# Graph attention layer followed by an iterated feed-forward block

A Trainium2 kernel in raw Bass, and a series of changes to it. Each change is traced through the code, then its result is given.

`prepare` loads the edge lists and node features, normalises and projects the nodes, and writes each node's projected features with attention logits to `haug` and logits alone to `adz`. `attend` walks the padded edges in 124 steps of 13 columns: gpsimd gathers source rows into a ring of four `G` slots, the scalar and vector engines form weights and run a segmented running sum, and sync stores each slot to `sums`. `scan_ffn` gathers each node's last sum, adds the node's own share, and then runs 30 iterations of a normalised feed-forward update over chunks of two tiles. Every engine has its own instruction stream, and explicit semaphores order transfers, slot reuse and PSUM banks. Loops are partly written out in Python and partly `Fori`, with wait values computed from the turn index.

## The inputs

The reference program's inputs, by name, type and shape:

~~~text
x: float32 [6250, 256]
src: int32 [206250]
dst: int32 [206250]
L0_gnn_W: float32 [256, 256]
L0_gnn_att_src: float32 [4, 64]
L0_gnn_att_dst: float32 [4, 64]
L0_gnn_bias: float32 [256]
L0_ffn_ln_w: float32 [256]
L0_ffn_ln_b: float32 [256]
L0_ffn_W: float32 [256, 256]
L0_ffn_b: float32 [256]
~~~

## The kernel

This version passes the check below. Parts that the changes do not touch are left out, as marked.

~~~python
import concourse.bass as bass
from concourse import mybir
from contextlib import ExitStack
F32 = mybir.dt.float32
I32 = mybir.dt.int32
U32 = mybir.dt.uint32
BF16 = mybir.dt.bfloat16
ALU = mybir.AluOpType
ACT = mybir.ActivationFunctionType
AX = mybir.AxisListType
N, C, H, HID = 6250, 256, 4, 64
E_IN = 206250
P = 128
NT = -(-N // P)
NX = NT + NT % 2
NODES = P * NT
FULL = N // NT
REST = N - FULL * NT
assert FULL == P - 1
HR = HID + 1
SUMS = H * HR
ROW = SUMS + H
T = 13
STEPS = 124
CW = T * STEPS
EPAD = P * CW
E_LAST = E_IN - (P - 1) * CW
assert 0 < E_LAST <= CW
R = 4
TURNS = STEPS // R
assert TURNS * R == STEPS
L = T + 1
SB = 403
NSB = EPAD // SB
assert NSB * SB == EPAD and NSB == 4 * P and CW == 4 * SB
NS = NT + 1
SQ = 10
assert NS % SQ == 0
QT = 7
NQ = NT // QT
assert NQ * QT == NT
NEG = -1.0e30
SLOPE = 0.2
EPS = 1e-5
PAD_DST = 8191
ITERS = 30
CH = 2
NC = NX // CH
U = 5
assert NC % U == 0 and CH == 2
HS = 100.0
class Chain:
    def __init__(self, eng, sem):
        self.eng, self.sem, self.base, self.n, self.reg = eng, sem, 0, 0, 0
    def add(self, ins):
        self.n += 1
        return ins.then_inc(self.sem, 1)
    def mark(self):
        return self.base + self.n
    def wait(self, mark=None):
        self.eng.wait_ge(self.sem, self.reg + (self.mark() if mark is None else mark))
def turns(eng, count, body, chain=None, written=1):
    for i in range(written):
        start = chain.n if chain else 0
        body(i)
    if chain:
        per = chain.n - start
        chain.base, chain.n = chain.base + chain.n, 0
    with eng.Fori(written, count) as i:
        if chain:
            chain.reg = (i - written) * per
        body(i)
    if chain:
        assert chain.n == per
        chain.base, chain.n, chain.reg = chain.base + per * (count - written), 0, 0
def back(i, u, lag, ring):
    turns_back = (max(lag - u, 0) + ring - 1) // ring
    if isinstance(i, int) and i < turns_back:
        return None
    return i - turns_back, u - lag + turns_back * ring
def schedule(stages, ring):
    def body(i):
        for u in range(ring):
            for stage, lag in stages:
                at = back(i, u, lag, ring)
                if at:
                    stage(*at)
    return body
def drain(stages, ring, steps):
    for extra in range(max(lag for _, lag in stages)):
        for stage, lag in stages:
            if lag > extra:
                k = steps + extra - lag
                stage(k // ring, k % ring)
def part_tiles(b):
    return b * QT, NX if b == NQ - 1 else (b + 1) * QT
def wait_count(eng, sem, count):
    if isinstance(count, int) and count <= 0:
        return
    eng.wait_ge(sem, count)
def node_rows(ap, b):
    t0, t1 = b * QT, (b + 1) * QT
    whole = ap[0:FULL * NT, :].rearrange("(p i) c -> p i c", i=NT)[:, t0:t1, :]
    n = min(max(REST - t0, 0), QT)
    rest = ap[FULL * NT + t0:FULL * NT + t0 + n, :].rearrange("(a i) c -> a i c", a=1) if n else None
    return t0, t1, whole, rest, n
def build(nc, x, src, dst, gW, att_src, att_dst, gbias, ln_w, ln_b, fW, fb, out):
    dram = dict(
        srcp=nc.dram_tensor("srcp", (EPAD,), U32).ap(),
        dstp=nc.dram_tensor("dstp", (NSB, SB), I32).ap(),
        haug=nc.dram_tensor("haug", (NODES, ROW), F32).ap(),
        adn=nc.dram_tensor("adn", (NODES, 2 * H), F32).ap(),
        adz=nc.dram_tensor("adz", (EPAD + NODES, H), F32).ap(),
        sums=nc.dram_tensor("sums", (EPAD + 1, ROW), F32).ap(),
    )
    with ExitStack() as ctx:
        sb = lambda name, shape, dt=F32: ctx.enter_context(nc.sbuf_tensor(name, shape, dt))
        sem = lambda name: ctx.enter_context(nc.semaphore(name))
        res = dict(
            ident=sb("ident", [P, P]),
            ones=sb("ones", [P, P]),
            X=sb("X", [P, NX, C]),
            half_neg=sb("half_neg", [P, NX]),
            bst=sb("bst", [P, NX, 6]),
            mv=sb("mv", [P, NX, 2]),
            ve=sb("ve", [P, NX]),
            rstd=sb("rstd", [P, NX]),
            nmr=sb("nmr", [P, NX]),
            adsum=sb("adsum", [P, NT, 2 * H]),
            eself=sb("eself", [P, NT, H]),
            end_idx=sb("end_idx", [P, NT], U32),
            e1_idx=sb("e1_idx", [P, 1], U32),
            maskneg=sb("maskneg", [P, P]),
            tail=sb("tail", [P, ROW]),
            WT=sb("WT", [P, 2, C]),
            b100=sb("b100", [P, C]),
        )
        with ExitStack() as mid:
            sbm = lambda name, shape, dt=F32: mid.enter_context(nc.sbuf_tensor(name, shape, dt))
            res |= dict(KEEP=sbm("KEEP", [P, CW]), ZC=sbm("ZC", [P, CW]), AD=sbm("AD", [P, H, CW]))
            prepare(nc, sem, res, dram, x, src, dst, gW, att_src, att_dst, gbias, ln_w, ln_b, fW, fb)
            attend(nc, sem, res, dram)
        scan_ffn(nc, sem, res, dram, out)
def prepare(nc, sem, res, dram, x, src, dst, gW, att_src, att_dst, gbias, ln_w, ln_b, fW, fb):
# ... lines 145 to 147 left out
    KEEP, ZC, AD = res["KEEP"], res["ZC"], res["AD"]
    srcp, dstp, haug, adn, adz, sums = (dram[n] for n in ("srcp", "dstp", "haug", "adn", "adz", "sums"))
    RL = 6
    WID = ROW + 2 * H
    ZR = (EPAD + NODES) // P
    assert ZR * P == EPAD + NODES
    with ExitStack() as ctx:
        sb = lambda name, shape, dt=F32: ctx.enter_context(nc.sbuf_tensor(name, shape, dt))
        pb = lambda name: ctx.enter_context(nc.psum_tensor(name, [P, 512], F32))
        D = sb("D", [P, CW], I32)
# ... lines 158 to 176 left out
        JB = 4
# ... lines 178 to 182 left out
        LR = sb("LR", [P, RL, SB], I32)
# ... lines 184 to 188 left out
        W = sb("W", [P, 2, C])
# ... lines 190 to 210 left out
        s_in = sem("s_in")
        s_d = sem("s_d")
        s_x = [sem(f"s_x{b}") for b in range(NQ)]
        s_dpad = sem("s_dpad")
        s_pads = sem("s_pads")
# ... lines 216 to 218 left out
        s_dstp = sem("s_dstp")
        s_misc = sem("s_misc")
        s_lastd = sem("s_lastd")
        s_lastbc = sem("s_lastbc")
        s_cidx = sem("s_cidx")
        s_lr = [sem(f"s_lr{i}") for i in range(RL)]
        s_cnt1 = sem("s_cnt1")
        s_cnt2 = sem("s_cnt2")
        s_begin = sem("s_begin")
        s_adz0 = sem("s_adz0")
        s_scat = sem("s_scat")
        s_adn = sem("s_adn")
        s_ad0 = sem("s_ad0")
        s_raw = sem("s_raw")
        s_fill = sem("s_fill")
        s_stats = sem("s_stats")
        s_rstd = sem("s_rstd")
# ... lines 236 to 238 left out
        s_h = sem("s_h")
        s_hrow = sem("s_hrow")
        s_adsum = sem("s_adsum")
        s_hst = [sem(f"s_hst{i}") for i in range(2)]
        s_wf = sem("s_wf")
        s_wt = sem("s_wt")
        s_dprep = sem("s_dprep")
        s_pprep = sem("s_pprep")
        with nc.Block() as block:
            @block.sync
            def _(sp):
                sp.wait_ge(s_dpad, 1)
                sp.dma_start(D[0:P - 1, :], dst[0:(P - 1) * CW].rearrange("(p c) -> p c", c=CW)).then_inc(s_d, 16)
                sp.dma_start(D[P - 1:P, 0:E_LAST], dst[(P - 1) * CW:E_IN].rearrange("(a c) -> a c", a=1)).then_inc(s_d, 16)
                sp.wait_ge(s_d, 32)
                sp.dma_start(dstp.rearrange("(p b) c -> p (b c)", p=P), D[:, :]).then_inc(s_dstp, 16)
                sp.wait_ge(s_xpad, 1)
                for b in range(NQ):
                    t0, t1, whole, rest, n = node_rows(x, b)
                    sp.dma_start(X[0:FULL, t0:t1, :], whole).then_inc(s_x[b], 16)
                    if n:
                        sp.dma_start(X[FULL:P, t0:t0 + n, :], rest).then_inc(s_x[b], 16)
                sp.wait_ge(s_zero, 1)
                for q in range(4):
                    sp.dma_start(adz.rearrange("(p c) h -> p (c h)", p=P)[:, q * ZR:(q + 1) * ZR],
                                 raw[:, 0:ZR // 4 + 1, :].rearrange("p c h -> p (c h)")[:, 0:ZR]).then_inc(s_adz0, 16)
                sp.wait_ge(s_pads, 1)
                sp.dma_start(srcp[0:E_IN].rearrange("(p c) -> p c", c=1650), src.rearrange("(p c) -> p c", c=1650)).then_inc(s_misc, 16)
                sp.dma_start(srcp[E_IN:EPAD].rearrange("(a c) -> a c", a=1), pads[:, :]).then_inc(s_misc, 16)
                sp.dma_start(sums[EPAD:EPAD + 1, :], nullrow[:, :]).then_inc(s_misc, 16)
                for b in range(NQ):
                    sp.wait_ge(s_hrow, (b + 1) * QT)
                    sp.dma_start(haug.rearrange("(p i) c -> p i c", i=NT)[:, b * QT:(b + 1) * QT, :],
                                 hrow[:, b % 2, :, :]).then_inc(s_hst[b % 2], 16)
                sp.wait_ge(s_adsum, NT)
                sp.dma_start(adn.rearrange("(p i) c -> p i c", i=NT), adsum[:, :, :]).then_inc(s_adn, 16)
                sp.wait_ge(s_scat, 16 * NT)
                sp.dma_start(raw[:, :, :], adz[0:EPAD, :].rearrange("(p c) h -> p c h", c=CW)).then_inc(s_raw, 16)
                sp.wait_ge(s_hst[0], 16 * ((NQ + 1) // 2))
                sp.wait_ge(s_hst[1], 16 * (NQ // 2))
                sp.wait_ge(s_misc, 16 * 3)
            @block.scalar
            def _(act):
                act.dma_start(W[:, :, :], gW.rearrange("(k p) n -> p k n", p=P)).then_inc(s_in, 16)
                act.dma_start(attb[:, 0, :], att_src.rearrange("h f -> (h f)").partition_broadcast(P)).then_inc(s_in, 16)
                act.dma_start(attb[:, 1, :], att_dst.rearrange("h f -> (h f)").partition_broadcast(P)).then_inc(s_in, 16)
                act.dma_start(gbb[:, :], gbias.partition_broadcast(P)).then_inc(s_in, 16)
                act.dma_start(fWs[:, :, :], fW.rearrange("(k p) n -> p k n", p=P)).then_inc(s_in, 16)
                act.dma_start(lnwb[:, :], ln_w.partition_broadcast(P)).then_inc(s_in, 16)
                act.dma_start(lnbb[:, :], ln_b.partition_broadcast(P)).then_inc(s_in, 16)
                with nc.allow_non_contiguous_dma(reason="a bias as a column"):
                    act.dma_start(fbc[:, :], fb.rearrange("(k p) -> p k", p=P)).then_inc(s_in, 16)
                def normalise(t):
                    if t >= 2:
                        act.wait_ge(s_xt, t - 1)
                    act.wait_ge(s_rstd, t + 1)
                    nc.scalar.activation(xn[:, t % 2, :], X[:, t, :], ACT.Identity,
                                         scale=rstd[:, t:t + 1], bias=nmr[:, t:t + 1]).then_inc(s_xn, 1)
                def copy_x(t):
                    act.wait_ge(s_xt, t + 1)
                    if t >= 2:
                        act.wait_ge(s_h, t - 1)
                    nc.scalar.activation(xT[:, t % 2, :, :], ps_xt[t % 2][:, 0:C].rearrange("p (k n) -> p k n", k=2),
                                         ACT.Copy).then_inc(s_xtc, 1)
                def copy_logits(t):
                    act.wait_ge(s_hrow, t + 1)
                    nc.scalar.activation(adsum[:, t, :], ps_h[t % 2][:, ROW:WID], ACT.Copy).then_inc(s_adsum, 1)
                for t in range(NT + 2):
                    if t < NT:
                        normalise(t)
                    if 1 <= t < NT + 1:
                        copy_x(t - 1)
                    if t >= 2:
                        copy_logits(t - 2)
            @block.gpsimd
            def _(pool):
                ch = Chain(pool, s_pprep)
                g = nc.gpsimd
                g.memset(D[96:P, E_LAST:CW], PAD_DST).then_inc(s_dpad, 1)
                pool.wait_ge(s_dpad, 1)
                g.iota(iota_i[:, :], pattern=[[1, P]], base=0, channel_multiplier=0)
                g.iota(part_i[:, :], pattern=[[0, 1]], base=0, channel_multiplier=1)
                g.iota(nid_i[:, :], pattern=[[1, NS]], base=0, channel_multiplier=NT)
                g.memset(ones[:, :], 1.0).then_inc(s_iota, 1)
                g.memset(pads[:, :], 0)
                ch.add(g.memset(nullrow[:, :], 0.0))
                ch.wait()
                g.memset(nullrow[:, SUMS:ROW], NEG).then_inc(s_pads, 1)
                ch.add(g.memset(half_neg[:, :], -0.5))
                def find_rows(q):
                    pool.wait_ge(s_cidx, q + 1)
                    if q == 0:
                        pool.wait_ge(s_dstp, 16)
                    for i in range(q * SQ, (q + 1) * SQ):
                        if i >= RL:
                            pool.wait_ge(s_cnt2, i - RL + 1)
                        pool.indirect_dma_start(out=LR[:, i % RL, :], out_offset=None, in_=dstp[:, :],
                                                in_offset=bass.IndirectOffsetOnAxis(ap=cidx[:, i:i + 1], axis=0),
                                                ).then_inc(s_lr[i % RL], 16)
                def roots(b):
                    t0, t1 = b * QT, (b + 1) * QT
                    pool.wait_ge(s_stats, b + 1)
                    ch.wait()
                    ch.add(g.tensor_tensor(rstd[:, t0:t1], ve[:, t0:t1], half_neg[:, t0:t1], ALU.pow))
                    ch.wait()
                    ch.add(g.tensor_tensor(nmr[:, t0:t1], rstd[:, t0:t1], mv[:, t0:t1, 0], ALU.mult))
                    ch.wait()
                    g.tensor_scalar(nmr[:, t0:t1], nmr[:, t0:t1], -1.0, None, ALU.mult).then_inc(s_rstd, t1 - t0)
                find_rows(0)
                roots(0)
                roots(1)
                find_rows(1)
                roots(2)
                roots(3)
                find_rows(2)
                roots(4)
                roots(5)
                find_rows(3)
                roots(6)
                find_rows(4)
                pool.wait_ge(s_adz0, 16 * 4)
                pool.wait_ge(s_begin, 1)
                for t in range(NT):
                    pool.wait_ge(s_adsum, t + 1)
                    pool.indirect_dma_start(out=adz[:, :], out_offset=bass.IndirectOffsetOnAxis(ap=begin_idx[:, t:t + 1], axis=0),
                                            in_=adsum[:, t, 0:H], in_offset=None).then_inc(s_scat, 16)
                pool.wait_ge(s_adn, 16)
                pool.indirect_dma_start(out=ad0[:, :], out_offset=None, in_=adn[:, :],
                                        in_offset=bass.IndirectOffsetOnAxis(ap=first_idx[:, 0:1], axis=0)).then_inc(s_ad0, 16)
            @block.vector
            def _(dve):
                ch = Chain(dve, s_dprep)
                v = nc.vector
                v.memset(X[96:P, REST:NX, :], 0.0)
                v.memset(X[0:96, NT:NX, :], 0.0).then_inc(s_xpad, 1)
                v.memset(raw[:, 0:ZR // 4 + 1, :], 0.0).then_inc(s_zero, 1)
                ch.add(v.memset(W2[:, :, :], 0.0))
                dve.wait_ge(s_iota, 1)
                v.tensor_copy(iota_k[:, :], iota_i[:, :])
                v.tensor_copy(nid[:, :], nid_i[:, :])
                ch.add(v.tensor_copy(part[:, :], part_i[:, :]))
                ch.wait()
                v.tensor_scalar(ident[:, :], iota_k[:, :], part[:, :], None, ALU.is_equal)
                ch.add(v.tensor_scalar(tri[:, :], iota_k[:, :], part[:, :], None, ALU.is_lt))
                dve.wait_ge(s_d, 32)
                v.tensor_copy(first[:, :], D[:, 0:1])
                ch.add(v.tensor_copy(lasts[:, :], D[:, SB - 1:CW:SB]))
                ch.wait()
                for j in range(4):
                    last = v.tensor_scalar(lastd[:, j, :], ident[:, :], lasts[:, j:j + 1], None, ALU.mult)
                last.then_inc(s_lastd, 1)
                v.tensor_copy(first_idx[:, :], first[:, :])
# ... lines 391 to 399 left out
                def count_edges(q):
                    for i in range(q * SQ, (q + 1) * SQ):
                        dve.wait_ge(s_lr[i % RL], 16 * (i // RL + 1))
                        if i >= JB:
                            dve.wait_ge(s_cnt2, i - JB + 1)
                        v.tensor_scalar(junk2[:, i % JB, :], LR[:, i % RL, :], nid[:, i:i + 1], 0.0, ALU.is_lt, ALU.add,
                                        accum_out=cnt2[:, i:i + 1]).then_inc(s_cnt2, 1)
                def stats(b):
                    t0, t1 = b * QT, (b + 1) * QT
                    dve.wait_ge(s_x[b], 32 if t0 < REST else 16)
                    for t in range(t0, t1):
                        last = v.bn_stats(bst[:, t, :], X[:, t, :])
                    ch.add(last)
                    ch.wait()
                    for t in range(t0, t1):
                        last = v.bn_aggr(mv[:, t, :], bst[:, t, :])
                    ch.add(last)
                    ch.wait()
                    v.tensor_scalar(ve[:, t0:t1], mv[:, t0:t1, 1], EPS, None, ALU.add).then_inc(s_stats, 1)
                def rows(t):
                    b = t // QT
                    dve.wait_ge(s_h, t + 1)
                    if b >= 2 and t % QT == 0:
                        dve.wait_ge(s_hst[b % 2], 16 * (b // 2))
                    v.tensor_tensor(hrow[:, b % 2, t % QT, :], ps_h[t % 2][:, 0:ROW], brow[:, :], ALU.add).then_inc(s_hrow, 1)
                count_blocks(0)
                stats(0)
# ... lines 427 to 532 left out
            def _(pe):
                mm = nc.tensor.matmul
                pe.wait_ge(s_lastd, 1)
                pe.wait_ge(s_iota, 1)
                mm(ps_last[:, :], ones[:, :], lastd[:, :, :].rearrange("p j q -> p (j q)"), start=True, stop=True).then_inc(s_lastbc, 1)
                def transposes(t):
                    pe.wait_ge(s_xn, t + 1)
                    if t >= 2:
                        pe.wait_ge(s_xtc, t - 1)
                    for k in range(2):
                        last = nc.tensor.transpose(ps_xt[t % 2][:, k * P:(k + 1) * P], xn[:, t % 2, k * P:(k + 1) * P], ident[:, :])
                    last.then_inc(s_xt, 1)
                def project(t):
                    pe.wait_ge(s_xtc, t + 1)
                    if t >= 2:
                        pe.wait_ge(s_adsum, t - 1)
                    for k in range(2):
                        last = mm(ps_h[t % 2][:, 0:WID], xT[:, t % 2, k, :], W2[:, k, :], start=(k == 0), stop=(k == 1))
                    last.then_inc(s_h, 1)
                pe.wait_ge(s_wf, 1)
                for t in range(NT + 1):
                    if t < NT:
                        transposes(t)
                    if t:
                        project(t - 1)
                pe.wait_ge(s_wf, 2)
                for a in range(2):
                    for k in range(2):
                        nc.tensor.transpose(ps_wt[a][:, k * P:(k + 1) * P], fWr[:, k, a * P:(a + 1) * P], ident[:, :])
                for k in range(2):
                    last = mm(ps_b[:, k * P:(k + 1) * P], ones[:, :], bdiag[:, k, :], start=True, stop=True)
                last.then_inc(s_wt, 1)
def attend(nc, sem, res, dram):
    KEEP, ZC, AD, tail = res["KEEP"], res["ZC"], res["AD"], res["tail"]
    srcp, haug, sums = dram["srcp"], dram["haug"], dram["sums"]
    with ExitStack() as ctx:
        sb = lambda name, shape, dt=F32: ctx.enter_context(nc.sbuf_tensor(name, shape, dt))
        pb = lambda name: ctx.enter_context(nc.psum_tensor(name, [P, 512], F32))
        idx = sb("idx", [P, R, T], U32)
        G = sb("G", [P, R, T, ROW])
# ... lines 573 to 579 left out
        decay = sb("decay", [P, R, H])
        carried = sb("carried", [P, 2, SUMS])
        MB = 6
        LEAD = 4
        ps_m = [pb(f"ps_m{i}") for i in range(MB)]
        ps_w = [pb(f"ps_w{i}") for i in range(2)]
        s_g = [sem(f"s_g{u}") for u in range(R)]
        s_idx = [sem(f"s_idx{u}") for u in range(R)]
        s_st = [sem(f"s_st{u}") for u in range(R)]
        s_init = sem("s_init")
        s_keep = sem("s_keep")
        s_el = sem("s_el")
        s_w = sem("s_w")
        s_max = sem("s_max")
        s_carried = sem("s_carried")
        s_sums = sem("s_sums")
        s_datt = sem("s_datt")
        s_tail = sem("s_tail")
        def by_head(ap):
            return ap.rearrange("p (h l) -> p h l", l=L)
        with nc.Block() as block:
            @block.sync
            def _(sp):
                def load_idx(i, u):
                    wait_count(sp, s_g[u], i * (16 * T))
                    sp.nop(nofuse=True)
                    sp.dma_start(idx[:, u, :], srcp.rearrange("(p c) -> p c", c=CW)[:, bass.ds((i * R + u) * T, T)]).then_inc(s_idx[u], 16)
                def store(i, u):
                    k = i * R + u
                    if isinstance(k, int) and k == STEPS - 1:
                        sp.wait_ge(s_max, STEPS)
                        sp.wait_ge(s_sums, STEPS)
                    else:
                        sp.wait_ge(s_carried, k + 2)
                    sp.nop(nofuse=True)
                    sp.dma_start(sums[0:EPAD, :].rearrange("(p c) f -> p c f", c=CW)[:, bass.ds(k * T, T), :],
                                 G[:, u, :, :]).then_inc(s_st[u], 16)
                with nc.allow_non_contiguous_dma(reason="a step's indices of each partition"):
                    stages = [(load_idx, 0), (store, R)]
                    turns(sp, TURNS, schedule(stages, R), written=2)
                    drain(stages, R, STEPS)
                for u in range(R):
                    sp.wait_ge(s_st[u], TURNS * 16)
            @block.gpsimd
            def _(pool):
                def gather(i):
                    for u in range(R):
                        wait_count(pool, s_st[u], i * 16)
                        pool.wait_ge(s_idx[u], (i + 1) * 16)
                        pool.nop(nofuse=True)
                        for t in range(T):
                            pool.indirect_dma_start(
                                out=G[:, u, t, :], out_offset=None, in_=haug[:, :],
                                in_offset=bass.IndirectOffsetOnAxis(ap=idx[:, u, t:t + 1], axis=0),
                            ).then_inc(s_g[u], 16)
                turns(pool, TURNS, gather)
            @block.scalar
            def _(act):
                def bounds(i, u):
                    k = i * R + u
                    wait_count(act, s_sums, k + 1 - R)
                    act.nop(nofuse=True)
                    nc.scalar.activation(by_head(reset[:, u, 0:H * L])[:, :, 1:L],
                                         ZC[:, bass.ds(k * T, T)].unsqueeze(1).to_broadcast([P, H, T]), ACT.Copy)
                    nc.scalar.activation(keep[:, u, :], KEEP[:, bass.ds(k * T, T)], ACT.Copy).then_inc(s_keep, 1)
                def weights(i, u):
                    act.wait_ge(s_el, i * R + (u + 1))
                    nc.scalar.activation(by_head(lz[:, (u + 1) % R, :])[:, :, 0:1], by_head(bm[:, u, :])[:, :, T:L], ACT.Copy)
                    nc.scalar.activation(ps_w[u % 2][:, 0:H * L], el[:, u, :], ACT.Exp).then_inc(s_w, 1)
                    nc.scalar.activation(decay[:, u, :].unsqueeze(2), by_head(el[:, u, :])[:, :, 0:1], ACT.Exp)
                    nc.scalar.activation(G[:, u, :, SUMS:ROW], by_head(bm[:, u, :])[:, :, 1:L].rearrange("p h t -> p t h"),
                                         ACT.Copy).then_inc(s_max, 1)
                def carry(i, u):
                    k = i * R + u
                    if isinstance(k, int) and k == 0:
                        return
                    act.wait_ge(s_sums, k)
                    act.wait_ge(s_max, k + 1)
                    for h in range(H):
                        last = nc.scalar.activation(carried[:, u % 2, h * HR:(h + 1) * HR], G[:, (u - 1) % R, T - 1, h * HR:(h + 1) * HR],
                                                    ACT.Copy, scale=decay[:, u, h:h + 1])
                    last.then_inc(s_carried, 1)
                act.wait_ge(s_init, 1)
                stages = [(bounds, 0), (weights, 1), (carry, 1)]
                turns(act, TURNS, schedule(stages, R), written=2)
                drain(stages, R, STEPS)
                act.wait_ge(s_sums, STEPS)
                nc.scalar.activation(tail[:, :], G[:, R - 1, T - 1, :], ACT.Copy).then_inc(s_tail, 1)
            @block.vector
            def _(dve):
                ch = Chain(dve, s_datt)
                v = nc.vector
                v.memset(carried[:, 0, :], 0.0).then_inc(s_carried, 1)
                v.memset(reset[:, :, :], NEG)
                v.memset(lz[:, 0, :], NEG).then_inc(s_init, 1)
                dve.wait_ge(s_init, 1)
                def logit_sum(i, u):
                    k = i * R + u
                    dve.wait_ge(s_g[u], (i + 1) * (16 * T))
                    dve.nop(nofuse=True)
                    ch.add(v.tensor_tensor(z[:, u, :, :], G[:, u, :, SUMS:ROW].rearrange("p t h -> p h t"),
                                           AD[:, :, bass.ds(k * T, T)], ALU.add))
                    at["z"] = ch.mark()
                def logit_leaky(i, u):
                    ch.wait(at["z"])
# ... lines 685 to 699 left out
                def below_max(i, u):
                    ch.wait(at["bm"])
                    v.tensor_tensor(el[:, u, :], lz[:, u, :], bm[:, u, :], ALU.subtract).then_inc(s_el, 1)
                def message(t):
                    def one(i, u):
                        if t == 0:
                            dve.wait_ge(s_w, i * R + (u + 1))
                        elif t == LEAD - 1:
                            wait_count(dve, s_sums, i * R + u)
                        w = by_head(ps_w[u % 2][:, 0:H * L])[:, :, 1 + t:2 + t].to_broadcast([P, H, HR])
                        ch.add(v.tensor_tensor(ps_m[(u * T + t) % MB][:, 0:SUMS].rearrange("p (h f) -> p h f", h=H),
                                               G[:, u, t, 0:SUMS].rearrange("p (h f) -> p h f", h=H), w, ALU.mult))
                        at["m", t] = ch.mark()
                    return one
                def add(t):
                    def one(i, u):
                        k = i * R + u
                        if t == 0:
                            dve.wait_ge(s_carried, k + 1)
                            ch.wait(at["m", 0])
                            before = carried[:, u % 2, :]
                        else:
                            ch.wait(max(at["m", t], at["s", t - 1]))
                            before = G[:, u, t - 1, 0:SUMS]
                        ins = v.scalar_tensor_tensor(out=G[:, u, t, 0:SUMS], in0=before, scalar=keep[:, u, t:t + 1],
                                                     in1=ps_m[(u * T + t) % MB][:, 0:SUMS], op0=ALU.mult, op1=ALU.add)
                        if t == T - 1:
                            ins.then_inc(s_sums, 1)
                        else:
                            ch.add(ins)
                            at["s", t] = ch.mark()
                    return one
                at = {}
                logits = {3: logit_sum, 4: logit_leaky, 5: max_forward, 6: max_backward, 7: below_max}
                stages = [(message(t), 1) for t in range(LEAD)]
                for t in range(T):
                    stages.append((add(t), 1))
                    if t + LEAD < T:
                        stages.append((message(t + LEAD), 1))
                    if t in logits:
                        stages.append((logits[t], 0))
                turns(dve, TURNS, schedule(stages, R), ch, written=2)
                drain(stages, R, STEPS)
def scan_ffn(nc, sem, res, dram, out):
    ident, ones, mv, rstd, nmr, ve, bst, half_neg = (res[n] for n in ("ident", "ones", "mv", "rstd", "nmr", "ve", "bst", "half_neg"))
    X, WT, b100, tail, maskneg = res["X"], res["WT"], res["b100"], res["tail"], res["maskneg"]
    eself, end_idx, e1_idx = res["eself"], res["end_idx"], res["e1_idx"]
    haug, sums = dram["haug"], dram["sums"]
    with ExitStack() as ctx:
        sb = lambda name, shape, dt=F32: ctx.enter_context(nc.sbuf_tensor(name, shape, dt))
        pb = lambda name: ctx.enter_context(nc.psum_tensor(name, [P, 512], F32))
# ... lines 751 to 762 left out
        S = sb("S", [P, 2, QT, ROW])
# ... lines 764 to 778 left out
        XB = [0, 1, 2, 0, 1]
        XD = [2, 2, 5, 3, 3]
# ... lines 781 to 811 left out
        s_fin = sem("s_fin")
        s_out = sem("s_out")
        TURNS_F = NC // U
        ALL = ITERS * NC
        def chunk_rows(ap, j):
            return ap[:, bass.ds(j * CH, CH), :].rearrange("p a c -> p (a c)")
        def iterate(eng, turn):
            turn(0, 0)
            turn(U, U)
            with eng.Fori(2, TURNS_F) as b:
                turn(b * U, b * U)
            with eng.Fori(1, ITERS) as it:
                with eng.Fori(0, TURNS_F) as b:
                    turn(it * NC + b * U, b * U)
        with nc.Block() as block:
            @block.sync
            def _(sp):
                for b in range(NQ):
                    if b >= 2:
                        sp.wait_ge(s_agg, b - 1)
                    sp.dma_start(own[:, b % 2, :, :],
                                 haug.rearrange("(p i) c -> p i c", i=NT)[:, b * QT:(b + 1) * QT, :]).then_inc(s_own[b], 16)
                parts = 0
                for b in range(NQ):
                    t0, t1, whole, rest, n = node_rows(out, b)
                    sp.wait_ge(s_fin, b + 1)
                    sp.dma_start(whole, X[0:FULL, t0:t1, :]).then_inc(s_out, 16)
                    parts += 1
                    if n:
                        sp.dma_start(rest, X[FULL:P, t0:t0 + n, :]).then_inc(s_out, 16)
                        parts += 1
                sp.wait_ge(s_out, 16 * parts)
            @block.gpsimd
            def _(pool):
                ch = Chain(pool, s_pffn)
                g = nc.gpsimd
                pool.indirect_dma_start(out=last_row[:, :], out_offset=None, in_=sums[:, :],
                                        in_offset=bass.IndirectOffsetOnAxis(ap=e1_idx[:, 0:1], axis=0)).then_inc(s_e1, 16)
                pool.wait_ge(s_fixed, 1)
                pool.indirect_dma_start(out=sums[:, :], out_offset=bass.IndirectOffsetOnAxis(ap=e1_idx[:, 0:1], axis=0),
                                        in_=fixed[:, :], in_offset=None).then_inc(s_merged, 16)
                pool.wait_ge(s_merged, 16)
                def ends(b):
                    if b >= 2:
                        pool.wait_ge(s_agg, b - 1)
                    for j in range(QT):
                        t = b * QT + j
                        pool.indirect_dma_start(out=S[:, b % 2, j, :], out_offset=None, in_=sums[:, :],
                                                in_offset=bass.IndirectOffsetOnAxis(ap=end_idx[:, t:t + 1], axis=0),
                                                ).then_inc(s_S[b % 2], 16)
                def roots(b):
                    t0, t1 = part_tiles(b)
                    pool.wait_ge(s_x1var, b + 1)
                    ch.add(g.tensor_tensor(rstd[:, t0:t1], ve[:, t0:t1], half_neg[:, t0:t1], ALU.pow))
                    ch.wait()
                    ch.add(g.tensor_scalar(rstd[:, t0:t1], rstd[:, t0:t1], HS, None, ALU.mult))
                    ch.wait()
                    ch.add(g.tensor_tensor(nmr[:, t0:t1], rstd[:, t0:t1], mv[:, t0:t1, 0], ALU.mult))
                    ch.wait()
                    g.tensor_scalar(nmr[:, t0:t1], nmr[:, t0:t1], -1.0, None, ALU.mult).then_inc(s_x1root, 1)
                for b in range(NQ):
                    ends(b)
                    if b >= 2:
                        roots(b - 2)
                roots(NQ - 2)
                roots(NQ - 1)
                def turn(q0, j0):
                    for u in range(U):
                        q = q0 + u
                        pool.wait_ge(s_tanh, q + 1)
                        wait_count(pool, s_silu, q + 1 - U)
                        pool.nop(nofuse=True)
                        g.tensor_tensor(h1[:, u, :], chunk_rows(Hs, j0 + u), th[:, u, :], ALU.add).then_inc(s_add, 1)
                        if not (isinstance(q, int) and q < 3):
                            root(q - 3, (u - 3) % U)
                def root(q, u):
                    pool.wait_ge(s_ve, q + 1)
                    pool.wait_ge(s_aff, q + (NC + 1 - U))
                    g.tensor_tensor(r100[:, u, :], cve[:, u, :], half_neg[:, 0:CH], ALU.pow).then_inc(s_r, 1)
                iterate(pool, turn)
                for q in range(ALL - 3, ALL):
                    root(q, q % U)
# ... lines 894 to 900 left out
                def shares(b):
                    act.wait_ge(s_below, b + 1)
                    nc.scalar.activation(share[:, b % 2, :, :, :], below[:, b % 2, :, :, :], ACT.Exp).then_inc(s_share, 1)
# ... lines 904 to 932 left out
                def copy_t(q, u):
                    act.wait_ge(s_xp, q + 1)
                    wait_count(act, s_prod, q + 1 - U)
                    nc.scalar.activation(h2T[:, u, :], ps_x[XB[u]][:, :], ACT.Copy).then_inc(s_h2T, 1)
# ... lines 937 to 952 left out
            def _(dve):
# ... lines 954 to 980 left out
                def shares(b):
# ... lines 982 to 986 left out
                    v.tensor_tensor(below[:, i, 0, :, :], S[:, i, :, SUMS:ROW], nmax[:, i, :, :], ALU.subtract)
                    v.tensor_tensor(below[:, i, 1, :, :], eself[:, t0:t1, :], nmax[:, i, :, :], ALU.subtract).then_inc(s_below, 1)
                def norms(b):
                    i = b % 2
# ... lines 991 to 997 left out
                    v.tensor_tensor(part[:, i, :, :, :], share[:, i, :, :, :],
                                    den[:, i, :, :].unsqueeze(1).to_broadcast([P, 2, QT, H]), ALU.mult).then_inc(s_part, 1)
                def tile_heads(ap, width):
                    return ap[:, :, 0:H * width].rearrange("p t (h f) -> p t h f", h=H)[:, :, :, 0:HID]
                def gathered(b):
                    i = b % 2
                    hs = tile_heads(Hs[:, b * QT:(b + 1) * QT, :], HID)
                    dve.wait_ge(s_part, b + 1)
                    ch.add(v.tensor_tensor(hs, tile_heads(S[:, i, :, :], HR),
                                           part[:, i, 0, :, :].unsqueeze(3).to_broadcast([P, QT, H, HID]),
                                           ALU.mult))
                    ch.wait()
                    dve.wait_ge(s_ownw, b + 1)
                    v.tensor_tensor(hs, hs, tile_heads(own[:, i, :, :], HR), ALU.add).then_inc(s_agg, 1)
                def added(b):
# ... lines 1013 to 1025 left out
                    ch.wait()
                    v.tensor_scalar(ve[:, t0:t1], mv[:, t0:t1, 1], EPS, None, ALU.add).then_inc(s_x1var, 1)
                for b in range(NQ):
                    shares(b)
# ... lines 1030 to 1034 left out
                def stats(q, u):
                    dve.wait_ge(s_silu, q + 1)
                    for a in range(CH):
                        last = v.bn_stats(cst[:, u, a, :], h2[:, u, a * C:(a + 1) * C])
                    last.then_inc(s_bn, 1)
# ... lines 1040 to 1045 left out
                def variance(q, u):
                    dve.wait_ge(s_bn, 2 * q + 2)
                    wait_count(dve, s_r, q + 1 - U)
                    v.tensor_scalar(cve[:, u, :], cmv[:, u, :, 1], EPS, 1.0 / (HS * HS), ALU.add, ALU.mult).then_inc(s_ve, 1)
# ... lines 1050 to 1058 left out
                AHEAD = 3
# ... lines 1060 to 1088 left out
            @block.tensor
            def _(pe):
                pe.wait_ge(s_tdiag, 1)
                nc.tensor.matmul(ps_x[0][:, :], ones[:, :], tdiag[:, :, :].rearrange("p h q -> p (h q)"),
                                 start=True, stop=True).then_inc(s_trow, 1)
                pe.wait_ge(s_tw, 1)
                for h in range(H):
                    last = nc.tensor.transpose(ps_x[1][:, h * P:(h + 1) * P], tw[:, h, :], ident[:, :])
                last.then_inc(s_twT, 1)
                pe.wait_ge(s_twc, 1)
                for h in range(H):
                    last = nc.tensor.matmul(ps_x[2][:, h * HR:(h + 1) * HR], twT[:, h, :], tail[:, h * HR:(h + 1) * HR],
                                            start=True, stop=True)
                last.then_inc(s_tsum, 1)
                def transposes(q, u):
                    pe.wait_ge(s_silu, q + 1)
                    wait_count(pe, s_h2T, q + 1 - XD[u])
                    for n in range(CH * 2):
                        last = nc.tensor.transpose(ps_x[XB[u]][:, n * P:(n + 1) * P], h2[:, u, n * P:(n + 1) * P], ident[:, :])
                    last.then_inc(s_xp, 1)
                def product(q, u):
                    pe.wait_ge(s_h2T, q + 1)
                    pe.wait_ge(s_aff, q + (NC + 1 - U))
                    for a in range(CH):
                        for k in range(2):
                            last = nc.tensor.matmul(ps_g[u][:, a * C:(a + 1) * C], h2T[:, u, (a * 2 + k) * P:(a * 2 + k + 1) * P],
                                                    WT[:, k, :], start=(k == 0), stop=(k == 1))
                    last.then_inc(s_prod, 1)
                def turn(q0, j0):
                    for u in range(U):
                        q = q0 + u
                        transposes(q, u)
                        if not (isinstance(q, int) and q < 2):
                            product(q - 2, (u - 2) % U)
                iterate(pe, turn)
                for q in range(ALL - 2, ALL):
                    product(q, q % U)
def kernel(x, src, dst, L0_gnn_W, L0_gnn_att_src, L0_gnn_att_dst, L0_gnn_bias,
# ... lines 1127 to 1138 left out
    args = [nc.dram_tensor(n, a.shape, mybir.dt.from_np(a.dtype), kind="ExternalInput").ap() for n, a in arrays.items()]
    out = nc.dram_tensor("out", (N, C), F32, kind="ExternalOutput").ap()
# ... lines 1141 to 1143 left out
~~~

## The check

Each version is built for the chip and then run in the instruction-level simulator with its race detector on. The run must end, and the outputs must be finite and agree with the reference within bounds. A version can fail by a data race (a PSUM bank conflict among them), a semaphore race, a deadlock, NaN or inf, wrong values, a read of memory that it has not written, or a refusal by the build. The simulator fills memory that was never written with NaN and refuses most reads of bytes that still belong to an earlier tile.

## Change 1, to the kernel above

~~~diff
--- before.py
+++ after.py
@@ -63,6 +63,8 @@
     for i in range(written):
         start = chain.n if chain else 0
         body(i)
+    if written == count:
+        return
     if chain:
         per = chain.n - start
         chain.base, chain.n = chain.base + chain.n, 0
@@ -100,10 +102,13 @@
     eng.wait_ge(sem, count)
 def node_rows(ap, b):
     t0, t1 = b * QT, (b + 1) * QT
-    whole = ap[0:FULL * NT, :].rearrange("(p i) c -> p i c", i=NT)[:, t0:t1, :]
+    pieces = []
+    for p0, p1 in ((0, FULL // 16 * 16), (FULL // 16 * 16, FULL)):
+        pieces.append((p0, p1, t0, t1, ap[p0 * NT:p1 * NT, :].rearrange("(p i) c -> p i c", i=NT)[:, t0:t1, :]))
     n = min(max(REST - t0, 0), QT)
-    rest = ap[FULL * NT + t0:FULL * NT + t0 + n, :].rearrange("(a i) c -> a i c", a=1) if n else None
-    return t0, t1, whole, rest, n
+    if n:
+        pieces.append((FULL, P, t0, t0 + n, ap[FULL * NT + t0:FULL * NT + t0 + n, :].rearrange("(a i) c -> a i c", a=1)))
+    return pieces
 def build(nc, x, src, dst, gW, att_src, att_dst, gbias, ln_w, ln_b, fW, fb, out):
     dram = dict(
         srcp=nc.dram_tensor("srcp", (EPAD,), U32).ap(),
@@ -248,22 +253,23 @@
             @block.sync
             def _(sp):
                 sp.wait_ge(s_dpad, 1)
-                sp.dma_start(D[0:P - 1, :], dst[0:(P - 1) * CW].rearrange("(p c) -> p c", c=CW)).then_inc(s_d, 16)
+                for p0, p1 in ((0, 112), (112, P - 1)):
+                    sp.dma_start(D[p0:p1, :], dst[p0 * CW:p1 * CW].rearrange("(p c) -> p c", c=CW)).then_inc(s_d, 16)
                 sp.dma_start(D[P - 1:P, 0:E_LAST], dst[(P - 1) * CW:E_IN].rearrange("(a c) -> a c", a=1)).then_inc(s_d, 16)
-                sp.wait_ge(s_d, 32)
+                sp.wait_ge(s_d, 48)
                 sp.dma_start(dstp.rearrange("(p b) c -> p (b c)", p=P), D[:, :]).then_inc(s_dstp, 16)
                 sp.wait_ge(s_xpad, 1)
                 for b in range(NQ):
-                    t0, t1, whole, rest, n = node_rows(x, b)
-                    sp.dma_start(X[0:FULL, t0:t1, :], whole).then_inc(s_x[b], 16)
-                    if n:
-                        sp.dma_start(X[FULL:P, t0:t0 + n, :], rest).then_inc(s_x[b], 16)
+                    for p0, p1, t0, t1, rows in node_rows(x, b):
+                        sp.dma_start(X[p0:p1, t0:t1, :], rows).then_inc(s_x[b], 16)
                 sp.wait_ge(s_zero, 1)
                 for q in range(4):
                     sp.dma_start(adz.rearrange("(p c) h -> p (c h)", p=P)[:, q * ZR:(q + 1) * ZR],
                                  raw[:, 0:ZR // 4 + 1, :].rearrange("p c h -> p (c h)")[:, 0:ZR]).then_inc(s_adz0, 16)
                 sp.wait_ge(s_pads, 1)
-                sp.dma_start(srcp[0:E_IN].rearrange("(p c) -> p c", c=1650), src.rearrange("(p c) -> p c", c=1650)).then_inc(s_misc, 16)
+                even = E_IN // P * P
+                sp.dma_start(srcp[0:even].rearrange("(p c) -> p c", p=P), src[0:even].rearrange("(p c) -> p c", p=P)).then_inc(s_misc, 16)
+                sp.dma_start(srcp[even:E_IN].rearrange("(a c) -> a c", a=1), src[even:E_IN].rearrange("(a c) -> a c", a=1)).then_inc(s_misc, 16)
                 sp.dma_start(srcp[E_IN:EPAD].rearrange("(a c) -> a c", a=1), pads[:, :]).then_inc(s_misc, 16)
                 sp.dma_start(sums[EPAD:EPAD + 1, :], nullrow[:, :]).then_inc(s_misc, 16)
                 for b in range(NQ):
@@ -406,7 +412,7 @@
                                         accum_out=cnt2[:, i:i + 1]).then_inc(s_cnt2, 1)
                 def stats(b):
                     t0, t1 = b * QT, (b + 1) * QT
-                    dve.wait_ge(s_x[b], 32 if t0 < REST else 16)
+                    dve.wait_ge(s_x[b], 48 if t0 < REST else 32)
                     for t in range(t0, t1):
                         last = v.bn_stats(bst[:, t, :], X[:, t, :])
                     ch.add(last)
@@ -616,7 +622,7 @@
                                  G[:, u, :, :]).then_inc(s_st[u], 16)
                 with nc.allow_non_contiguous_dma(reason="a step's indices of each partition"):
                     stages = [(load_idx, 0), (store, R)]
-                    turns(sp, TURNS, schedule(stages, R), written=2)
+                    turns(sp, TURNS, schedule(stages, R), written=TURNS)
                     drain(stages, R, STEPS)
                 for u in range(R):
                     sp.wait_ge(s_st[u], TURNS * 16)
@@ -632,7 +638,7 @@
                                 out=G[:, u, t, :], out_offset=None, in_=haug[:, :],
                                 in_offset=bass.IndirectOffsetOnAxis(ap=idx[:, u, t:t + 1], axis=0),
                             ).then_inc(s_g[u], 16)
-                turns(pool, TURNS, gather)
+                turns(pool, TURNS, gather, written=TURNS)
             @block.scalar
             def _(act):
                 def bounds(i, u):
@@ -661,7 +667,7 @@
                     last.then_inc(s_carried, 1)
                 act.wait_ge(s_init, 1)
                 stages = [(bounds, 0), (weights, 1), (carry, 1)]
-                turns(act, TURNS, schedule(stages, R), written=2)
+                turns(act, TURNS, schedule(stages, R), written=TURNS)
                 drain(stages, R, STEPS)
                 act.wait_ge(s_sums, STEPS)
                 nc.scalar.activation(tail[:, :], G[:, R - 1, T - 1, :], ACT.Copy).then_inc(s_tail, 1)
@@ -738,7 +744,7 @@
                         stages.append((message(t + LEAD), 1))
                     if t in logits:
                         stages.append((logits[t], 0))
-                turns(dve, TURNS, schedule(stages, R), ch, written=2)
+                turns(dve, TURNS, schedule(stages, R), ch, written=TURNS)
                 drain(stages, R, STEPS)
 def scan_ffn(nc, sem, res, dram, out):
     ident, ones, mv, rstd, nmr, ve, bst, half_neg = (res[n] for n in ("ident", "ones", "mv", "rstd", "nmr", "ve", "bst", "half_neg"))
@@ -833,12 +839,9 @@
                                  haug.rearrange("(p i) c -> p i c", i=NT)[:, b * QT:(b + 1) * QT, :]).then_inc(s_own[b], 16)
                 parts = 0
                 for b in range(NQ):
-                    t0, t1, whole, rest, n = node_rows(out, b)
                     sp.wait_ge(s_fin, b + 1)
-                    sp.dma_start(whole, X[0:FULL, t0:t1, :]).then_inc(s_out, 16)
-                    parts += 1
-                    if n:
-                        sp.dma_start(rest, X[FULL:P, t0:t0 + n, :]).then_inc(s_out, 16)
+                    for p0, p1, t0, t1, rows in node_rows(out, b):
+                        sp.dma_start(rows, X[p0:p1, t0:t1, :]).then_inc(s_out, 16)
                         parts += 1
                 sp.wait_ge(s_out, 16 * parts)
             @block.gpsimd
~~~

The change splits the loads of `D`, `X` and `srcp` and the stores of `out` into pieces of different partition counts, and writes out every turn of the four loops in `attend`. Two things are to be checked: whether the vector engine's wait on `s_d` covers every load into `D` before `first` and `lasts` are read, and whether the closing wait on `s_misc` covers every transfer that counts there.

`D` is filled by three loads: partitions 0 to 111, partitions 112 to 126, and partition 127 alone. Each adds 16 to `s_d`, so the full table stands at 48. Sync waits for 48 before writing `dstp`, but the vector engine keeps `dve.wait_ge(s_d, 32)` and then reads `D[:, 0:1]` and the `lasts` columns on all 128 partitions.

The Trainium skill's page on DMA says that completion is not FIFO per issuing engine and that early completions of a later DMA can fill a shared count. So 32 may come from the first two loads with partition 127 still outstanding, or from the last two with partitions 0 to 111 outstanding. The wait identifies neither pair, and `first` and `lasts` can be taken from rows that have not landed.

Four transfers now count on `s_misc`: 206208 indices, the remaining 42, `pads` and `nullrow`. They make 64 against a wait of `16 * 3`, a second fault. It is met later, since sync reaches it only after its `s_hrow` waits, which the vector engine feeds from `rows`, behind the wait on `s_d`.

Verdict: it fails with a semaphore race.

Result: the version failed with a semaphore race.

~~~text
SemaphoreRace: DVE (I-984) waits for semaphore $101 s_d >= 32, which can be met by SP (I-53) (incremented it to 16), SP (I-54) (incremented it to 32) and also by SP (I-54) (incremented it to 32), SP (I-55) (incremented it to 48): on hardware the wait may pass after either.
~~~

## Change 2, to the kernel above

~~~diff
--- before.py
+++ after.py
@@ -63,6 +63,8 @@
     for i in range(written):
         start = chain.n if chain else 0
         body(i)
+    if written == count:
+        return
     if chain:
         per = chain.n - start
         chain.base, chain.n = chain.base + chain.n, 0
@@ -100,10 +102,13 @@
     eng.wait_ge(sem, count)
 def node_rows(ap, b):
     t0, t1 = b * QT, (b + 1) * QT
-    whole = ap[0:FULL * NT, :].rearrange("(p i) c -> p i c", i=NT)[:, t0:t1, :]
+    pieces = []
+    for p0, p1 in ((0, FULL // 16 * 16), (FULL // 16 * 16, FULL)):
+        pieces.append((p0, p1, t0, t1, ap[p0 * NT:p1 * NT, :].rearrange("(p i) c -> p i c", i=NT)[:, t0:t1, :]))
     n = min(max(REST - t0, 0), QT)
-    rest = ap[FULL * NT + t0:FULL * NT + t0 + n, :].rearrange("(a i) c -> a i c", a=1) if n else None
-    return t0, t1, whole, rest, n
+    if n:
+        pieces.append((FULL, P, t0, t0 + n, ap[FULL * NT + t0:FULL * NT + t0 + n, :].rearrange("(a i) c -> a i c", a=1)))
+    return pieces
 def build(nc, x, src, dst, gW, att_src, att_dst, gbias, ln_w, ln_b, fW, fb, out):
     dram = dict(
         srcp=nc.dram_tensor("srcp", (EPAD,), U32).ap(),
@@ -248,22 +253,23 @@
             @block.sync
             def _(sp):
                 sp.wait_ge(s_dpad, 1)
-                sp.dma_start(D[0:P - 1, :], dst[0:(P - 1) * CW].rearrange("(p c) -> p c", c=CW)).then_inc(s_d, 16)
+                for p0, p1 in ((0, 112), (112, P - 1)):
+                    sp.dma_start(D[p0:p1, :], dst[p0 * CW:p1 * CW].rearrange("(p c) -> p c", c=CW)).then_inc(s_d, 16)
                 sp.dma_start(D[P - 1:P, 0:E_LAST], dst[(P - 1) * CW:E_IN].rearrange("(a c) -> a c", a=1)).then_inc(s_d, 16)
-                sp.wait_ge(s_d, 32)
+                sp.wait_ge(s_d, 48)
                 sp.dma_start(dstp.rearrange("(p b) c -> p (b c)", p=P), D[:, :]).then_inc(s_dstp, 16)
                 sp.wait_ge(s_xpad, 1)
                 for b in range(NQ):
-                    t0, t1, whole, rest, n = node_rows(x, b)
-                    sp.dma_start(X[0:FULL, t0:t1, :], whole).then_inc(s_x[b], 16)
-                    if n:
-                        sp.dma_start(X[FULL:P, t0:t0 + n, :], rest).then_inc(s_x[b], 16)
+                    for p0, p1, t0, t1, rows in node_rows(x, b):
+                        sp.dma_start(X[p0:p1, t0:t1, :], rows).then_inc(s_x[b], 16)
                 sp.wait_ge(s_zero, 1)
                 for q in range(4):
                     sp.dma_start(adz.rearrange("(p c) h -> p (c h)", p=P)[:, q * ZR:(q + 1) * ZR],
                                  raw[:, 0:ZR // 4 + 1, :].rearrange("p c h -> p (c h)")[:, 0:ZR]).then_inc(s_adz0, 16)
                 sp.wait_ge(s_pads, 1)
-                sp.dma_start(srcp[0:E_IN].rearrange("(p c) -> p c", c=1650), src.rearrange("(p c) -> p c", c=1650)).then_inc(s_misc, 16)
+                even = E_IN // P * P
+                sp.dma_start(srcp[0:even].rearrange("(p c) -> p c", p=P), src[0:even].rearrange("(p c) -> p c", p=P)).then_inc(s_misc, 16)
+                sp.dma_start(srcp[even:E_IN].rearrange("(a c) -> a c", a=1), src[even:E_IN].rearrange("(a c) -> a c", a=1)).then_inc(s_misc, 16)
                 sp.dma_start(srcp[E_IN:EPAD].rearrange("(a c) -> a c", a=1), pads[:, :]).then_inc(s_misc, 16)
                 sp.dma_start(sums[EPAD:EPAD + 1, :], nullrow[:, :]).then_inc(s_misc, 16)
                 for b in range(NQ):
@@ -276,7 +282,7 @@
                 sp.dma_start(raw[:, :, :], adz[0:EPAD, :].rearrange("(p c) h -> p c h", c=CW)).then_inc(s_raw, 16)
                 sp.wait_ge(s_hst[0], 16 * ((NQ + 1) // 2))
                 sp.wait_ge(s_hst[1], 16 * (NQ // 2))
-                sp.wait_ge(s_misc, 16 * 3)
+                sp.wait_ge(s_misc, 16 * 4)
             @block.scalar
             def _(act):
                 act.dma_start(W[:, :, :], gW.rearrange("(k p) n -> p k n", p=P)).then_inc(s_in, 16)
@@ -380,7 +386,7 @@
                 ch.wait()
                 v.tensor_scalar(ident[:, :], iota_k[:, :], part[:, :], None, ALU.is_equal)
                 ch.add(v.tensor_scalar(tri[:, :], iota_k[:, :], part[:, :], None, ALU.is_lt))
-                dve.wait_ge(s_d, 32)
+                dve.wait_ge(s_d, 48)
                 v.tensor_copy(first[:, :], D[:, 0:1])
                 ch.add(v.tensor_copy(lasts[:, :], D[:, SB - 1:CW:SB]))
                 ch.wait()
@@ -406,7 +412,7 @@
                                         accum_out=cnt2[:, i:i + 1]).then_inc(s_cnt2, 1)
                 def stats(b):
                     t0, t1 = b * QT, (b + 1) * QT
-                    dve.wait_ge(s_x[b], 32 if t0 < REST else 16)
+                    dve.wait_ge(s_x[b], 48 if t0 < REST else 32)
                     for t in range(t0, t1):
                         last = v.bn_stats(bst[:, t, :], X[:, t, :])
                     ch.add(last)
@@ -661,7 +667,7 @@
                     last.then_inc(s_carried, 1)
                 act.wait_ge(s_init, 1)
                 stages = [(bounds, 0), (weights, 1), (carry, 1)]
-                turns(act, TURNS, schedule(stages, R), written=2)
+                turns(act, TURNS, schedule(stages, R), written=TURNS)
                 drain(stages, R, STEPS)
                 act.wait_ge(s_sums, STEPS)
                 nc.scalar.activation(tail[:, :], G[:, R - 1, T - 1, :], ACT.Copy).then_inc(s_tail, 1)
@@ -738,7 +744,7 @@
                         stages.append((message(t + LEAD), 1))
                     if t in logits:
                         stages.append((logits[t], 0))
-                turns(dve, TURNS, schedule(stages, R), ch, written=2)
+                turns(dve, TURNS, schedule(stages, R), ch, written=TURNS)
                 drain(stages, R, STEPS)
 def scan_ffn(nc, sem, res, dram, out):
     ident, ones, mv, rstd, nmr, ve, bst, half_neg = (res[n] for n in ("ident", "ones", "mv", "rstd", "nmr", "ve", "bst", "half_neg"))
@@ -833,12 +839,9 @@
                                  haug.rearrange("(p i) c -> p i c", i=NT)[:, b * QT:(b + 1) * QT, :]).then_inc(s_own[b], 16)
                 parts = 0
                 for b in range(NQ):
-                    t0, t1, whole, rest, n = node_rows(out, b)
                     sp.wait_ge(s_fin, b + 1)
-                    sp.dma_start(whole, X[0:FULL, t0:t1, :]).then_inc(s_out, 16)
-                    parts += 1
-                    if n:
-                        sp.dma_start(rest, X[FULL:P, t0:t0 + n, :]).then_inc(s_out, 16)
+                    for p0, p1, t0, t1, rows in node_rows(out, b):
+                        sp.dma_start(rows, X[p0:p1, t0:t1, :]).then_inc(s_out, 16)
                         parts += 1
                 sp.wait_ge(s_out, 16 * parts)
             @block.gpsimd
~~~

The change splits the `D`, `X`, `srcp` and `out` transfers into pieces, adjusts waits on their semaphores, and writes out the scalar and vector loops of `attend`. Two things are to be checked: whether the waits on `s_d`, `s_x` and `s_misc` count every piece posted, and whether the written-out loops, with the early return in `turns`, keep the counts that the looped sync and gpsimd streams expect.

Three loads into `D` add 48 to `s_d`, and both sync and the vector engine wait for 48. `node_rows` yields two pieces per block and a third when `n` is nonzero. With `REST` 27 and `QT` 7 that means blocks starting at 0, 7, 14 and 21, the same test as `t0 < REST`, so `s_x[b]` totals 48 there and 32 elsewhere, as `stats` asks. `srcp` takes 206208 and 42 elements in two transfers; with `pads` and `nullrow`, `s_misc` reaches 64, matching `16 * 4`. Each of these waits equals its full total, so no subset of pieces can meet it.

The written-out turns pass `i` from 0 to 30. Stages with lag 1 run 123 steps there, and `drain`, called after `turns` returns, runs step 123. `s_sums` and `s_max` end at 124, and `s_carried` does too with the memset's one, so `store` at step 122 gets its `k + 2`. The early return leaves `chain.base` and `chain.reg` at 0 while `chain.n` keeps counting, so the marks in `at` are true totals during `drain`.

Verdict: it passes the check.

Result: the version passed the check.

## Change 3, on top of change 2

~~~diff
--- before.py
+++ after.py
@@ -30,6 +30,7 @@
 TURNS = STEPS // R
 assert TURNS * R == STEPS
 L = T + 1
+FLY = 4
 SB = 403
 NSB = EPAD // SB
 assert NSB * SB == EPAD and NSB == 4 * P and CW == 4 * SB
@@ -231,7 +232,7 @@
         s_cnt2 = sem("s_cnt2")
         s_begin = sem("s_begin")
         s_adz0 = sem("s_adz0")
-        s_scat = sem("s_scat")
+        s_scat = [sem(f"s_scat{q}") for q in range(FLY)]
         s_adn = sem("s_adn")
         s_ad0 = sem("s_ad0")
         s_raw = sem("s_raw")
@@ -278,7 +279,8 @@
                                  hrow[:, b % 2, :, :]).then_inc(s_hst[b % 2], 16)
                 sp.wait_ge(s_adsum, NT)
                 sp.dma_start(adn.rearrange("(p i) c -> p i c", i=NT), adsum[:, :, :]).then_inc(s_adn, 16)
-                sp.wait_ge(s_scat, 16 * NT)
+                for q in range(FLY):
+                    sp.wait_ge(s_scat[q], 16 * ((NT - q + FLY - 1) // FLY))
                 sp.dma_start(raw[:, :, :], adz[0:EPAD, :].rearrange("(p c) h -> p c h", c=CW)).then_inc(s_raw, 16)
                 sp.wait_ge(s_hst[0], 16 * ((NQ + 1) // 2))
                 sp.wait_ge(s_hst[1], 16 * (NQ // 2))
@@ -366,8 +368,9 @@
                 pool.wait_ge(s_begin, 1)
                 for t in range(NT):
                     pool.wait_ge(s_adsum, t + 1)
+                    wait_count(pool, s_scat[t % FLY], 16 * (t // FLY))
                     pool.indirect_dma_start(out=adz[:, :], out_offset=bass.IndirectOffsetOnAxis(ap=begin_idx[:, t:t + 1], axis=0),
-                                            in_=adsum[:, t, 0:H], in_offset=None).then_inc(s_scat, 16)
+                                            in_=adsum[:, t, 0:H], in_offset=None).then_inc(s_scat[t % FLY], 16)
                 pool.wait_ge(s_adn, 16)
                 pool.indirect_dma_start(out=ad0[:, :], out_offset=None, in_=adn[:, :],
                                         in_offset=bass.IndirectOffsetOnAxis(ap=first_idx[:, 0:1], axis=0)).then_inc(s_ad0, 16)
@@ -589,7 +592,7 @@
         LEAD = 4
         ps_m = [pb(f"ps_m{i}") for i in range(MB)]
         ps_w = [pb(f"ps_w{i}") for i in range(2)]
-        s_g = [sem(f"s_g{u}") for u in range(R)]
+        s_g = [sem(f"s_g{q}") for q in range(FLY)]
         s_idx = [sem(f"s_idx{u}") for u in range(R)]
         s_st = [sem(f"s_st{u}") for u in range(R)]
         s_init = sem("s_init")
@@ -603,11 +606,16 @@
         s_tail = sem("s_tail")
         def by_head(ap):
             return ap.rearrange("p (h l) -> p h l", l=L)
+        def gathered(eng, k):
+            for q in range(FLY):
+                eng.wait_ge(s_g[q], 16 * (((k + 1) * T - q + FLY - 1) // FLY))
         with nc.Block() as block:
             @block.sync
             def _(sp):
                 def load_idx(i, u):
-                    wait_count(sp, s_g[u], i * (16 * T))
+                    k = i * R + u
+                    if k >= R:
+                        gathered(sp, k - R)
                     sp.nop(nofuse=True)
                     sp.dma_start(idx[:, u, :], srcp.rearrange("(p c) -> p c", c=CW)[:, bass.ds((i * R + u) * T, T)]).then_inc(s_idx[u], 16)
                 def store(i, u):
@@ -622,7 +630,7 @@
                                  G[:, u, :, :]).then_inc(s_st[u], 16)
                 with nc.allow_non_contiguous_dma(reason="a step's indices of each partition"):
                     stages = [(load_idx, 0), (store, R)]
-                    turns(sp, TURNS, schedule(stages, R), written=2)
+                    turns(sp, TURNS, schedule(stages, R), written=TURNS)
                     drain(stages, R, STEPS)
                 for u in range(R):
                     sp.wait_ge(s_st[u], TURNS * 16)
@@ -634,11 +642,13 @@
                         pool.wait_ge(s_idx[u], (i + 1) * 16)
                         pool.nop(nofuse=True)
                         for t in range(T):
+                            n = (i * R + u) * T + t
+                            wait_count(pool, s_g[n % FLY], 16 * (n // FLY))
                             pool.indirect_dma_start(
                                 out=G[:, u, t, :], out_offset=None, in_=haug[:, :],
                                 in_offset=bass.IndirectOffsetOnAxis(ap=idx[:, u, t:t + 1], axis=0),
-                            ).then_inc(s_g[u], 16)
-                turns(pool, TURNS, gather)
+                            ).then_inc(s_g[n % FLY], 16)
+                turns(pool, TURNS, gather, written=TURNS)
             @block.scalar
             def _(act):
                 def bounds(i, u):
@@ -681,7 +691,7 @@
                 dve.wait_ge(s_init, 1)
                 def logit_sum(i, u):
                     k = i * R + u
-                    dve.wait_ge(s_g[u], (i + 1) * (16 * T))
+                    gathered(dve, k)
                     dve.nop(nofuse=True)
                     ch.add(v.tensor_tensor(z[:, u, :, :], G[:, u, :, SUMS:ROW].rearrange("p t h -> p h t"),
                                            AD[:, :, bass.ds(k * T, T)], ALU.add))
~~~

The change spreads the scatters into `adz` and the gathers into `G` over `FLY` semaphores each, waits for a semaphore's previous transfer before reusing it, and writes out the sync and gpsimd loops. Two things are to be checked: whether `gathered` waits on each `s_g[q]` for all its gathers through step `k`, and whether the `s_scat[q]` waits cover all `NT` scatters before `raw` is loaded.

Gather `n = (i * R + u) * T + t` increments `s_g[n % FLY]` after gpsimd has waited for `16 * (n // FLY)` there. Each of the four semaphores therefore has at most one gather in flight. The Trainium skill's page on DMA asks for one semaphore per in-flight slot, because a shared count can be filled by a later DMA; here 16 times m means exactly the first m gathers of that residue. `gathered` needs the number of `n` below `(k + 1) * T` with residue `q`. For step 0 its formula gives 4, 3, 3 and 3, which is all 13. `logit_sum` waits for its own step, and `load_idx` waits for step `k - R`, the last reader of `idx[:, u, :]`. Sync, gpsimd and vector turns are all written out, so `k` is an integer.

The 49 scatters go to `s_scat[t % FLY]`, each after the preceding one on its semaphore. Sync's formula asks for 13, 12, 12 and 12 completions, a sum of 49. Every scatter into `adz` has landed before the load of `raw` is issued.

Verdict: it passes the check.

Result: the version passed the check.

## Change 4, on top of change 2

~~~diff
--- before.py
+++ after.py
@@ -622,7 +622,7 @@
                                  G[:, u, :, :]).then_inc(s_st[u], 16)
                 with nc.allow_non_contiguous_dma(reason="a step's indices of each partition"):
                     stages = [(load_idx, 0), (store, R)]
-                    turns(sp, TURNS, schedule(stages, R), written=2)
+                    turns(sp, TURNS, schedule(stages, R), written=TURNS)
                     drain(stages, R, STEPS)
                 for u in range(R):
                     sp.wait_ge(s_st[u], TURNS * 16)
@@ -638,7 +638,7 @@
                                 out=G[:, u, t, :], out_offset=None, in_=haug[:, :],
                                 in_offset=bass.IndirectOffsetOnAxis(ap=idx[:, u, t:t + 1], axis=0),
                             ).then_inc(s_g[u], 16)
-                turns(pool, TURNS, gather)
+                turns(pool, TURNS, gather, written=TURNS)
             @block.scalar
             def _(act):
                 def bounds(i, u):
@@ -667,7 +667,7 @@
                     last.then_inc(s_carried, 1)
                 act.wait_ge(s_init, 1)
                 stages = [(bounds, 0), (weights, 1), (carry, 1)]
-                turns(act, TURNS, schedule(stages, R), written=TURNS)
+                turns(act, TURNS, schedule(stages, R), written=2)
                 drain(stages, R, STEPS)
                 act.wait_ge(s_sums, STEPS)
                 nc.scalar.activation(tail[:, :], G[:, R - 1, T - 1, :], ACT.Copy).then_inc(s_tail, 1)
~~~

The change writes out every turn of the sync and gpsimd loops in `attend` and returns the scalar engine's loop there to two written turns followed by `Fori`. Two things are to be checked: whether the looped `bounds`, `weights` and `carry` wait at the counts of `s_sums`, `s_el` and `s_max` that each step needs, and whether the written-out `load_idx`, `store` and `gather` keep their order over `idx` and `G`.

The scalar loop writes turns 0 and 1 and runs `Fori` from 2 to 30. Its waits are expressions of `i`: `bounds` needs `s_sums` at `k + 1 - R`, `weights` needs `s_el` at its step plus one, and `carry` needs `s_sums` at `k` and `s_max` at `k + 1`. For lag 1, `back` turns `u = 0` into turn `i - 1`, slot 3, and `drain` adds step 123. The integer special case in `carry`, `k == 0`, falls in a written turn. `s_max` ends at 124, and 123 carries plus the memset bring `s_carried` to 124, which `store` at step 122 asks for.

In the written-out sync turns, `load_idx(i, u)` waits for `i * 208` on `s_g[u]`, so all 13 gathers of the slot's previous step have finished reading `idx`. `store(i - 1, u)` follows it, and `drain` runs stores 120 to 123, the last with its own wait on `s_max` and `s_sums`. `gather` waits for `s_st[u]` at `i * 16`, so the slot's previous contents of `G` are stored before being overwritten, and for `s_idx[u]` at `(i + 1) * 16`.

Verdict: it passes the check.

Result: the version passed the check.
